# A change to a kernel

A Trainium2 kernel in raw Bass. Each change is traced through the code before it is run; then its result is given, and at the end why.

## The inputs

From the reference program:

~~~python
kernel_name = 'mk_early_fusion_d2_tok_img1024_r4_7502e7'
~~~

The reference program's inputs, by name, type and shape:

~~~text
x: float32 [32, 3, 224, 224]
txt: float32 [32, 77, 256]
L0_tok_W: float32 [768, 256]
L0_attn_Wq: float32 [1024, 256]
L0_attn_Wk: float32 [256, 256]
L0_attn_Wv: float32 [256, 256]
L0_attn_Wo: float32 [256, 1024]
L0_ffn_U1: float32 [256, 64]
L0_ffn_V1: float32 [64, 1024]
L0_ffn_b1: float32 [1024]
L0_ffn_U2: float32 [1024, 64]
L0_ffn_V2: float32 [64, 256]
L0_ffn_b2: float32 [256]
L1_attn_Wq: float32 [16, 256, 16]
L1_attn_Wk: float32 [16, 256, 16]
L1_attn_Wv: float32 [16, 256, 16]
L1_attn_gn_weight: float32 [256]
L1_attn_gn_bias: float32 [256]
L1_attn_Wout: float32 [256, 256]
L1_ffn_gate_w: float32 [256, 8]
L1_ffn_gate_b: float32 [8]
L1_ffn_expert_w: float32 [8, 256, 512]
L1_ffn_expert_b: float32 [8, 512]
L1_ffn_out_w: float32 [512, 256]
L1_ffn_out_b: float32 [256]
~~~

## The kernel

This version passes the check below. Parts that the changes do not touch are left out, as marked.

~~~python
import concourse.bass as bass
import numpy as np
from concourse import mybir
from contextlib import ExitStack
F32 = mybir.dt.float32
F32R = mybir.dt.float32r
U32 = mybir.dt.uint32
ALU = mybir.AluOpType
ACT = mybir.ActivationFunctionType
B, IMG_TOK, TXT_TOK, D = 32, 196, 77, 256
S = IMG_TOK + TXT_TOK
SP = S + 1
P = 128
CH = [(0, 128), (128, 128), (256, S - 256)]
PATCH_F = 768
FK = PATCH_F // P
NH, NKV, HD = 16, 4, 64
CAP = 30.0
D_FF, RANK = 1024, 64
MF = D_FF // P
RP = 8
NE, EH = 8, 512
# ... lines 23 to 26 left out
TW = S + 1 - 256
def build(nc, xT, txt, consts, w, out):
    ctx = ExitStack()
    with ctx:
        def sb(name, shape, dt=F32):
            return ctx.enter_context(nc.sbuf_tensor(name, shape, dt))
        def sem(name):
            return ctx.enter_context(nc.semaphore(name))
# ... lines 35 to 41 left out
        wq = halves("wq", [P, 2, NH * HD])
        wk = halves("wk", [P, 2, 2 * NKV * HD])
        wv = halves("wv", [P, 2, NKV * HD])
        wo = halves("wo", [P, 8, D])
        u1 = halves("u1", [P, 2, P])
        v1 = halves("v1", [P, D_FF])
        rwq = halves("rwq", [P, 2, D])
        rwk = halves("rwk", [P, 2, D])
# ... lines 50 to 57 left out
        wout = sb("wout", [P, 2, D])
# ... lines 59 to 65 left out
        tmask = sb("tmask", [CH[2][1], TW])
# ... lines 67 to 73 left out
        banks = ctx.enter_context(nc.psum_tensor("banks", [P, 8, 512], F32))
        psum = [banks[:, n, :] for n in range(8)]
        S_BANK, O_BANK, D_BANK, Y = psum[0:2], psum[2], psum[3], psum[4:8]
        QKV_BANK = [psum[0], psum[1], Y[0], Y[3]]
        def three(x, w):
            return ((x[0], w[0]), (x[0], w[1]), (x[1], w[0]))
        stage1 = ExitStack()
        with stage1:
            def sb1(name, shape, dt=F32):
                return stage1.enter_context(nc.sbuf_tensor(name, shape, dt))
# ... lines 84 to 119 left out
            def _(sp):
# ... lines 121 to 133 left out
            def _(pool):
# ... lines 135 to 148 left out
            def _(pe):
                pe.wait_ge(w_lo, 1)
                def embed(i, k, reuse):
# ... lines 152 to 156 left out
                    for t, (x, y, f) in enumerate(pairs):
                        mm = nc.tensor.matmul(psum[k][:, 0:D], x[:, k % 2, f, :], y[:, f, :], start=(t == 0), stop=(t == len(pairs) - 1))
# ... lines 159 to 166 left out
                for n in range(2 * NE):
# ... lines 168 to 171 left out
                    for t in range(4):
                        mm = nc.tensor.matmul(psum[n % 4][:, 0:D], ewT[:, e % 2, t, kd * P:(kd + 1) * P], ow[:, t, :],
                                              start=(t == 0), stop=(t == 3))
                    mm.then_inc(fuse_ps, 1)
                for t in range(4):
                    mm = nc.tensor.matmul(psum[4][0:NE, 0:D], ebT[:, t, :], ow[:, t, :], start=(t == 0), stop=(t == 3))
                mm.then_inc(fuse_ps, 1)
            @block.vector
            def _(dve):
# ... lines 181 to 215 left out
            def _(act):
# ... lines 217 to 256 left out
        with stage2:
            def sb2(name, shape, dt=F32):
                return stage2.enter_context(nc.sbuf_tensor(name, shape, dt))
            def sem2(name):
                return stage2.enter_context(nc.semaphore(name))
            h_in = sb2("h_in", [P, 3, D])
            h = sb2("h", [P, 3, D])
            h_out = sb2("h_out", [P, 3, D])
            st = {n: sb2(f"ln_st{n}", [P, 3, 6]) for n in (1, 2, 3)}
            mv = {n: sb2(f"ln_mv{n}", [P, 3, 2]) for n in (1, 2, 3)}
            ve = {n: sb2(f"ln_ve{n}", [P, 3]) for n in (1, 2, 3)}
            rs = {n: sb2(f"ln_rs{n}", [P, 3]) for n in (1, 2, 3)}
            xn = {n: sb2(f"xn{n}", [P, 3, D]) if n == 2 else h_in for n in (1, 2)}
            xt = {n: (sb2(f"xt_hi{n}", [P, 2, SP], F32R), sb2(f"xt_lo{n}", [P, 2, SP], F32R)) for n in (1, 2)}
            xn[3], xt[3] = xn[2], xt[2]
            qt = (sb2("qt_hi", [P, 8, SP], F32R), sb2("qt_lo", [P, 8, SP], F32R))
            kt = (sb2("kt_hi", [P, NKV, SP], F32R), sb2("kt_lo", [P, NKV, SP], F32R))
# ... lines 274 to 280 stand in the diff
            pt = sb2("pt", [P, SP], F32R)
            gelu = sb2("gelu", [P, MF, SP])
            qf = sb2("qf", [P, SP])
            rq = sb2("rq", [P, 2, 2, SP])
            rk = sb2("rk", [P, 2, SP])
            rkt = sb2("rkt", [P, 2, D])
            rv = sb2("rv", [P, 3, RP, 2, 32])
            state = sb2("state", [P, 4, P])
            rs_sb = [sb2("rs_sb", [P, 4, 2, 2, P]),
                     gelu[:, :, :].rearrange("p m t -> p (m t)")[:, 0:16 * P].rearrange("p (r m e q) -> p r m e q", r=4, m=2, e=2)]
            ct = sb2("ct", [P, 2, SP])
            gst = sb2("gst", [P, 2, 6])
            gmv = sb2("gmv", [P, 2, 2])
            gsq = sb2("gsq", [P, 2])
            gm = sb2("gm", [P, 2, 2])
# ... lines 296 to 300 left out
            gms = sb2("gms", [P, 2])
            gbi = sb2("gbi", [P, 2])
            zeroed = sem2("zeroed")
            hin_in = sem2("hin_in")
            h_in_dma = sem2("h_in_dma")
            hout_dma = sem2("hout_dma")
            ln_mv = {n: sem2(f"ln_mv_done{n}") for n in (1, 2, 3)}
            ln_rs = {n: sem2(f"ln_rs_done{n}") for n in (1, 2, 3)}
            xn_done = {n: sem2(f"xn_done{n}") for n in (1, 2, 3)}
            xt_ps = {n: sem2(f"xt_ps{n}") for n in (1, 2, 3)}
            xt_act = {n: sem2(f"xt_act{n}") for n in (1, 2, 3)}
            xt_dve = {n: sem2(f"xt_dve{n}") for n in (1, 2, 3)}
            oproj_ps, att_added = sem2("oproj_ps"), sem2("att_added")
            qkv_ps, qk_hi, qk_lo, v_saved = (sem2(n) for n in ("qkv_ps", "qk_hi", "qk_lo", "v_saved"))
# ... lines 315 to 320 stand in the diff
            qf_ps, qf_saved = sem2("qf_ps"), sem2("qf_saved")
            b2_added, ffo_ps, ffn_added = sem2("b2_added"), sem2("ffo_ps"), sem2("ffn_added")
            rq_ps, rq_saved = sem2("rq_ps"), sem2("rq_saved")
            rk_ps, rk_saved = sem2("rk_ps"), sem2("rk_saved")
            rv_ps, rv_saved = sem2("rv_ps"), sem2("rv_saved")
            rkt_ps, rkt_saved = sem2("rkt_ps"), sem2("rkt_saved")
            state_ps, state_saved = sem2("state_ps"), sem2("state_saved")
            rs_ps, rs_masked = sem2("rs_ps"), sem2("rs_masked")
            rpv_ps, ct_saved = sem2("rpv_ps"), sem2("ct_saved")
            gn_ps, gn_dve, gn_pool, cn_done = sem2("gn_ps"), sem2("gn_dve"), sem2("gn_pool"), sem2("cn_done")
            wo_ps, ret_added = sem2("wo_ps"), sem2("ret_added")
            XT_BANK = {1: 6, 2: 4, 3: 5}
# ... lines 333 to 342 stand in the diff
            def turns(eng, turn):
                turn(0, False, True)
                turn(1, True, True)
# ... lines 346 to 350 left out
            def _(sp):
                def load(dst, n, s):
# ... lines 353 to 355 left out
                    sp.dma_start(dst[:, 0, :], h_img[bass.ds(r, P), :]).then_inc(s, 16)
                    sp.dma_start(dst[0:k, 1, :], h_img[bass.ds(r + P, k), :]).then_inc(s, 16)
                    sp.dma_start(dst[k:P, 1, :], txt[bass.ds(t, P - k), :]).then_inc(s, 16)
                    sp.dma_start(dst[0:CH[2][1], 2, :], txt[bass.ds(t + P - k, CH[2][1]), :]).then_inc(s, 16)
                def turn(i, prev, nxt):
# ... lines 361 to 368 left out
                    else:
                        sp.wait_ge(ret_added, 3 * (i - 1) + 3)
                        store(i - 1)
                def store(n):
                    sp.dma_start(h_ret[bass.ds(n * S, 2 * P), :].rearrange("(c p) d -> p c d", p=P), h_out[:, 0:2, :])\
                        .then_inc(hout_dma, 16)
                    sp.dma_start(h_ret[bass.ds(n * S + 2 * P, CH[2][1]), :], h_out[0:CH[2][1], 2, :]).then_inc(hout_dma, 16)
# ... lines 376 to 379 left out
            def _(pool):
                def ln_pow(n, e):
                    pool.wait_ge(ln_mv[n], 3 * e + 3)
                    nc.gpsimd.tensor_tensor(ve[n][:, :], mv[n][:, :, 1], eps[:, :], ALU.add).then_inc(ln_rs[n], 1)
                    pool.wait_ge(ln_rs[n], 2 * e + 1)
                    nc.gpsimd.tensor_tensor(rs[n][:, :], ve[n][:, :], half[:, :], ALU.pow).then_inc(ln_rs[n], 1)
# ... lines 386 to 402 stand in the diff
                            pool.wait_ge(xn_done[2], 3 * a + 3)
                            nc.gpsimd.tensor_tensor(h[:, 0:2, :], h[:, 0:2, :], b2[:, None, :].to_broadcast([P, 2, D]), ALU.add)\
                                .then_inc(b2_added, 1)
                            nc.gpsimd.tensor_tensor(h[0:CH[2][1], 2, :], h[0:CH[2][1], 2, :], b2[0:CH[2][1], :], ALU.add)\
                                .then_inc(b2_added, 1)
                        if hh == 3 and nxt:
# ... lines 409 to 421 stand in the diff
                        .then_inc(ot_lo, 1)
                pool.wait_ge(zeroed, ZEROED)
                ln_pow(1, 0)
                turns(pool, turn)
            @block.scalar
            def _(act):
                def ln_evac(n, e):
                    act.wait_ge(xt_ps[n], e + 1)
                    nc.scalar.activation(xt[n][0][:, :, 0:S], banks[:, XT_BANK[n]:XT_BANK[n] + 2, 0:S], ACT.Copy).then_inc(xt_act[n], 1)
# ... lines 431 to 449 stand in the diff
                            if hh >= 4:
                                act.wait_ge(pv_ps, NH * i + hh - 3)
                            nc.scalar.activation(probs[:, hh % 4, :], S_BANK[hh % 2][:, 0:420], ACT.Tanh,
# ... lines 453 to 479 stand in the diff
                        for m in range(4 * hh - 8, 4 * hh - 4):
# ... lines 481 to 489 stand in the diff
                                cp = nc.scalar.activation(
# ... lines 491 to 498 stand in the diff
                                             ACT.Copy).then_inc(ct_saved, 1)
                    if hh == 14:
                        act.wait_ge(gn_dve, 12 * a + 12)
                        for m in range(2):
                            nc.scalar.activation(ct[:, m, 0:S], ct[:, m, 0:S], ACT.Identity,
                                                 scale=gsc[:, m:m + 1], bias=gbi[:, m:m + 1]).then_inc(cn_done, 1)
                act.wait_ge(zeroed, ZEROED)
                ln_evac(1, 0)
                turns(act, turn)
            @block.vector
            def _(dve):
                for t in [x[:, :, S:SP].bitcast(F32) for n in (1, 2) for x in xt[n]] + [
                          rv[:, :, :, :, :], mv[1][:, :, :], mv[2][:, :, :], mv[3][:, :, :], ct[:, :, :]]:
                    nc.vector.memset(t, 0.0).then_inc(zeroed, 1)
                nc.vector.memset(v[:, :, :, :], 1.0).then_inc(zeroed, 1)
                def ln_stats(n, e, src):
                    for c, (_, r) in enumerate(CH):
                        nc.vector.bn_stats(st[n][0:r, c, :], src[0:r, c, :])
                    dve.drain()
                    for c, (_, r) in enumerate(CH):
                        nc.vector.bn_aggr(mv[n][0:r, c, :], st[n][0:r, c, :]).then_inc(ln_mv[n], 1)
                def ln_apply(n, e, src):
                    dve.wait_ge(ln_rs[n], 2 * e + 2)
                    for c, (_, r) in enumerate(CH):
                        nc.vector.tensor_scalar(xn[n][0:r, c, :], src[0:r, c, :], mv[n][0:r, c, 0:1], rs[n][0:r, c:c + 1],
                                                ALU.subtract, ALU.mult).then_inc(xn_done[n], 1)
                def ln_evac(n, e):
                    dve.wait_ge(xt_act[n], e + 1)
                    nc.vector.tensor_tensor(xt[n][1][:, :, 0:S], banks[:, XT_BANK[n]:XT_BANK[n] + 2, 0:S],
                                            xt[n][0][:, :, 0:S].bitcast(F32), ALU.subtract).then_inc(xt_dve[n], 1)
# ... lines 529 to 588 stand in the diff
                                nc.vector.tensor_tensor(rq[:, m, e, :], RQ_BANK[m][:, 0:SP], dec_q[:, m, e, :], ALU.mult)\
                                    .then_inc(rq_saved, 1)
# ... lines 591 to 601 stand in the diff
                    for u in RS_AT.get(hh, ()):
                        dve.wait_ge(rs_ps, 9 * a + u + 1)
                        c = u // 4
                        n = CH[c][1]
                        if u == 8:
                            dve.wait_ge(rpv_ps, 3 * a + 1)
                            nc.vector.tensor_tensor(
                                rs_sb[0][0:n].rearrange("p r m e q -> p (r m e) q")[:, :, 0:n], RS_BANK(u)[0:n, 0:16 * n].rearrange("p (h q) -> p h q", q=n),
                                tri[0:n, None, 0:n].to_broadcast([n, NH, n]), ALU.mult).then_inc(rs_masked, 1)
                        else:
# ... lines 612 to 618 stand in the diff
                            nc.vector.bn_stats(gst[:, m, :], ct[:, m, 0:S]).then_inc(gn_dve, 1)
                        dve.drain()
                        for m in range(2):
                            nc.vector.bn_aggr(gmv[:, m, :], gst[:, m, :]).then_inc(gn_dve, 1)
                        dve.wait_ge(gn_dve, g + 4)
# ... lines 624 to 629 stand in the diff
                        nc.vector.tensor_tensor(gmm[:, :], gm[:, :, 0], gm[:, :, 0], ALU.mult).then_inc(gn_dve, 1)
                        dve.wait_ge(gn_dve, g + 8)
                        nc.vector.tensor_tensor(gvar[:, :], gm[:, :, 1], gmm[:, :], ALU.subtract).then_inc(gn_dve, 1)
                        dve.wait_ge(gn_pool, 2 * a + 2)
                        nc.vector.tensor_tensor(gsc[:, :], grs[:, :], gnw[:, :], ALU.mult).then_inc(gn_dve, 1)
                        dve.wait_ge(gn_dve, g + 10)
                        nc.vector.tensor_tensor(gms[:, :], gm[:, :, 0], gsc[:, :], ALU.mult).then_inc(gn_dve, 1)
                        dve.wait_ge(gn_dve, g + 11)
                        nc.vector.tensor_tensor(gbi[:, :], gnb[:, :], gms[:, :], ALU.subtract).then_inc(gn_dve, 1)
                    if hh == 15:
                        if not isinstance(a, int) or a > 0:
                            dve.wait_ge(hout_dma, 32 * a)
                        for c, (_, r) in enumerate(CH):
                            dve.wait_ge(wo_ps, 3 * a + c + 1)
                            nc.vector.tensor_tensor(h_out[0:r, c, :], Y[1 + c][0:r, 0:D], h[0:r, c, :], ALU.add).then_inc(ret_added, 1)
# ... lines 645 to 651 left out
            def _(pe):
                mm = nc.tensor.matmul
                def ln_transpose(n, e):
                    pe.wait_ge(xn_done[n], 3 * e + 3)
                    for k in range(2):
                        for c, (t, r) in enumerate(CH):
                            last = nc.tensor.transpose(psum[XT_BANK[n] + k][:, t:t + r], xn[n][0:r, c, k * P:(k + 1) * P], ident[0:r, 0:r])
                    last.then_inc(xt_ps[n], 1)
                def xt_ready(n, e):
                    pe.wait_ge(xt_dve[n], e + 1)
                def project(dst, pairs):
                    for t, (x, y) in enumerate(pairs):
                        last = mm(dst, x, y, start=(t == 0), stop=(t == len(pairs) - 1))
                    return last
                def features(dst, weight, cols, x):
                    return project(dst, [(w[:, k, cols[0]:cols[1]], y[:, k, :]) for k in range(2) for w, y in three(weight, x)])
                def tokens(dst, x, t, r, weight):
                    return project(dst, [(y[:, k, t:t + r], w[:, k, :]) for k in range(2) for y, w in three(x, weight)])
                def scores(i, hh):
                    g, j, s = hh // 4, hh // 2, 64 * (hh % 2)
# ... lines 672 to 677 stand in the diff
                    g, odd = hh // 4, hh % 2
# ... lines 679 to 685 stand in the diff
                        right = (probs[:, hh % 4, 0:SP], probs[:, hh % 4, SP:420], tail_p[:, hh % 2, hh // 2, :])[c]
                        last = mm(psum[2 + odd][:, t:SP], left, right, start=(c == 0), stop=(c == 2))
                    last.then_inc(pv_ps, 1)
                def turn(i, prev, nxt):
# ... lines 690 to 718 stand in the diff
                            s = 64 * (hh % 2)
                            last = project(psum[2 + hh % 2][0:r, hh // 2 * TW:(hh // 2 + 1) * TW],
# ... lines 721 to 763 stand in the diff
                            else:
                                pe.wait_ge(rk_saved, 2 * a + 1)
                            tokens(RV_BANK[c][0:r, 0:D], xt[3], t, r, rwv).then_inc(rv_ps, 1)
                        for c in range(2):
                            if c == 0:
                                pe.wait_ge(rk_saved, 2 * a + 2)
                            else:
# ... lines 771 to 777 stand in the diff
                            for m in range(2):
                                n = 2 * c + m
                                last = mm(Y[0][:, n * P:(n + 1) * P], rkt[:, c, m * P:(m + 1) * P], heads_of(c, m), start=True, stop=True)
                        last.then_inc(state_ps, 1)
                    for u in RS_AT.get(hh, ()):
# ... lines 783 to 787 left out
                        t, r = CH[c]
                        pairs = [pr + 4 * m for pr in range(4) for m in range(2)] if u == 8 else (u % 4, u % 4 + 4)
                        for n, pr in enumerate(pairs):
                            m, q = pr // 4, 32 * (pr % 4)
                            if n in (2, 4, 6):
                                pe.drain()
# ... lines 794 to 821 stand in the diff
                        pe.wait_ge(state_saved, a + 1)
                    else:
                        pe.wait_ge(ct_saved, 3 * a + c)
                    pe.wait_ge(rs_masked, 9 * a + (4, 8, 9)[c])
                    for m in range(2):
                        o = m * D
                        for cc in range(c):
                            for e in range(2):
                                mm(Y[0][:, o:o + r], state[:, 2 * cc + m, :], rq[:, m, e, t:t + r],
                                   start=(cc == 0 and e == 0), stop=False, skip_group_check=True)
                        for q in range(4):
                            pr = 4 * m + q
                            for e in range(2):
                                last = mm(Y[0][32 * q:32 * q + 32, o:o + r], rv[0:r, c, pr, e, :], rs_sb[c % 2][0:r, q, m, e, 0:r],
                                          start=(c == 0 and e == 0), stop=(e == 1), skip_group_check=True)
                    last.then_inc(rpv_ps, 1)
# ... lines 838 to 841 left out
        with stage3:
            def sb3(name, shape, dt=F32):
                return stage3.enter_context(nc.sbuf_tensor(name, shape, dt))
            def sem3(name):
                return stage3.enter_context(nc.semaphore(name))
# ... lines 847 to 871 left out
            XB, LB, HB, BB, EBK = psum[0], psum[1], psum[2], psum[3], psum[4:8]
# ... lines 873 to 875 left out
            def _(sp):
# ... lines 877 to 889 left out
            def _(pool):
# ... lines 891 to 900 left out
            def _(act):
# ... lines 902 to 923 left out
            def _(dve):
# ... lines 925 to 929 left out
                def normalise(n, k, r):
                    dve.wait_ge(e_rs, 2 * n + 2)
                    nc.vector.tensor_scalar(exn[0:r, k, :], eh[0:r, k, :], emv[0:r, k, 0:1], ers[0:r, k:k + 1],
                                            ALU.subtract, ALU.mult).then_inc(e_xn, 1)
# ... lines 934 to 988 left out
            def _(pe):
                mm = nc.tensor.matmul
                def turn_x(n, k, r):
                    pe.wait_ge(e_xn, n + 1)
                    for kk in range(2):
                        last = nc.tensor.transpose(XB[:, kk * P:kk * P + r], exn[0:r, k, kk * P:(kk + 1) * P], ident[0:r, 0:r])
                    last.then_inc(ext_ps, 1)
                def logits(n, k, r):
# ... lines 997 to 999 left out
                    for t, (x, g, kk) in enumerate(terms):
                        last = mm(LB[0:r, 0:NE], x[:, k, kk, 0:r], g[:, kk, :], start=(t == 0), stop=(t == 7))
# ... lines 1002 to 1007 left out
                def experts(n, k, r, q):
# ... lines 1009 to 1011 left out
                    for t, (x, g, kk) in enumerate(terms):
                        last = mm(EBK[q][0:r, :], x[:, k, kk, 0:r], g[:, kk, 2 * q:2 * q + 2, :], start=(t == 0), stop=(t == 5))
# ... lines 1014 to 1049 left out
        "wq": tiles(g["L0_attn_Wq"].T), "wk": tiles(np.concatenate([wkT, wkT], 2).reshape(D, 2 * NKV * HD)),
        "wv": tiles(g["L0_attn_Wv"].T), "wo": tiles(g["L0_attn_Wo"].T),
# ... lines 1052 to 1054 left out
        "rwq": tiles(heads(g["L1_attn_Wq"])), "rwk": tiles(heads(g["L1_attn_Wk"])), "rwv": tiles(heads(g["L1_attn_Wv"])),
        "gnw": g["L1_attn_gn_weight"].reshape(2, P).T, "gnb": g["L1_attn_gn_bias"].reshape(2, P).T,
        "wout": tiles(g["L1_attn_Wout"]), "gate_w": tiles(g["L1_ffn_gate_w"]),
# ... lines 1058 to 1094 left out
~~~

## The check

Each version is built for the chip and then run in the instruction-level simulator with its race detector on. The run must end, and the outputs must be finite and agree with the reference within bounds. A version can fail by a data race, a semaphore race, a deadlock, NaN or inf, wrong values, a read of memory that it has not written, or a refusal by the build. The simulator fills memory that was never written with NaN and refuses most reads of bytes that still belong to an earlier tile. The race detector takes semaphore waits and drains, with what follows from them, as order. Queue order serves between TensorE's matmuls and transposes, except in the row-tile case below; on another engine it does not order a compute instruction's write after an earlier compute instruction's read, whatever the distance. It also counts as data races, when nothing orders them, two engines on one PSUM bank and 32-partition quadrant, reads included; two matmuls from different row tiles of one tiling mode into one bank and quadrant; and two Pool instructions in which different Q7 cores both read or both write the same 16 partitions, the cores being counted from each operand's start partition. A wait on an engine's compute instruction covers its earlier compute instructions. Most reads of SBUF or PSUM bytes last written under another tensor's name are refused, padding included.

## Change 1, to the kernel above

~~~diff
--- before.py
+++ after.py
@@ -274,7 +274,7 @@
             v = sb2("v", [P, 3, 2 * NKV + 1, HD])
             probs = sb2("probs", [P, 4, 420])
             tail_p = sb2("tail_p", [CH[2][1], 2, NH // 2, TW])
-            den = sb2("den", [P, SP])
+            den = sb2("den", [P, 2, SP])
             ot_f = sb2("ot_f", [P, 2, SP])
             ot = (sb2("ot_hi", [P, 8, SP], F32R), sb2("ot_lo", [P, 8, SP], F32R))
             pt_hi = sb2("pt_hi", [P, SP], F32R)
@@ -315,6 +315,7 @@
             tail_ps, tail_act, tail_done = sem2("tail_ps"), sem2("tail_act"), sem2("tail_done")
             score_ps, cap_done, exp_done, prob_done = (sem2(n) for n in ("score_ps", "cap_done", "exp_done", "prob_done"))
             pv_ps, den_saved, inv_done = sem2("pv_ps"), sem2("den_saved"), sem2("inv_done")
+            pv_saved = sem2("pv_saved")
             ot_done, ot_hi, ot_lo = sem2("ot_done"), sem2("ot_hi_done"), sem2("ot_lo_done")
             p_ps, p_hi, p_saved = sem2("p_ps"), sem2("p_hi"), sem2("p_saved")
             ff_ps, gelu_done = sem2("ff_ps"), sem2("gelu_done")
@@ -333,10 +334,10 @@
             RV_BANK = (Y[3], Y[0], Y[1])
             def qkv_bank(u):
                 return QKV_BANK[u % 4]
-            OP_BANK = (Y[1], Y[2], Y[0])
+            OP_BANK = (Y[1][:, 0:D], Y[2][:, 0:D], Y[2][:, D:2 * D])
             ZEROED = 10
             RQ_BANK, RK_BANK, RKT_BANK = (Y[3], Y[0]), (Y[1], Y[2]), (Y[2], Y[3])
-            RS_AT = {9: (0, 1), 10: (2, 3), 11: (4, 5), 12: (6, 7, 8)}
+            RS_AT = {8: (0, 1), 9: (2, 3), 10: (4, 5), 11: (6, 7, 8)}
             def RS_BANK(u):
                 return Y[1 + u % 3]
             block = stage2.enter_context(nc.Block())
@@ -386,17 +387,19 @@
                 def turn(i, prev, nxt):
                     a = i - 1
                     if prev:
+                        attention_lo(a, 7)
                         ln_pow(2, a)
-                    if nxt is not None:
-                        pool.wait_ge(tail_act, 2 * i + 2)
-                        nc.gpsimd.tensor_tensor(tail_p[:, :, :, :].rearrange("p e h q -> p (e h) q"),
-                                                tail_p[:, :, :, :].rearrange("p e h q -> p (e h) q"),
-                                                tmask[:, None, :].to_broadcast([CH[2][1], NH, TW]), ALU.mult).then_inc(tail_done, 1)
                     for hh in range(NH):
                         if nxt is not None:
                             pool.wait_ge(exp_done, NH * i + hh + 1)
                             nc.gpsimd.tensor_tensor(probs[:, hh % 4, 0:W0], probs[:, hh % 4, 0:W0], pmask[:, :], ALU.mult)\
                                 .then_inc(prob_done, 1)
+                            if hh == 0:
+                                pool.wait_ge(tail_act, 2 * i + 2)
+                                nc.gpsimd.tensor_tensor(tail_p[:, :, :, :].rearrange("p e h q -> p (e h) q"),
+                                                        tail_p[:, :, :, :].rearrange("p e h q -> p (e h) q"),
+                                                        tmask[:, None, :].to_broadcast([CH[2][1], NH, TW]), ALU.mult)\
+                                    .then_inc(tail_done, 1)
                             if hh % 2 and hh >= 3:
                                 attention_lo(i, hh // 2 - 1)
                         if hh == 1 and prev:
@@ -409,13 +412,11 @@
                             ln_pow(1, i + 1)
                         if hh == 5 and prev:
                             ln_pow(3, a)
-                        if hh == 14 and prev:
+                        if hh == 13 and prev:
                             pool.wait_ge(gn_dve, 12 * a + 9)
                             nc.gpsimd.tensor_tensor(gve[:, :], gvar[:, :], eps[:, 0:2], ALU.add).then_inc(gn_pool, 1)
                             pool.wait_ge(gn_pool, 2 * a + 1)
                             nc.gpsimd.tensor_tensor(grs[:, :], gve[:, :], half[:, 0:2], ALU.pow).then_inc(gn_pool, 1)
-                    if nxt is not None:
-                        attention_lo(i, 7)
                 def attention_lo(i, j):
                     pool.wait_ge(ot_hi, 8 * i + j + 1)
                     nc.gpsimd.tensor_tensor(ot[1][:, j, :], ot_f[:, j % 2, :], ot[0][:, j, :].bitcast(F32), ALU.subtract)\
@@ -431,19 +432,19 @@
                 def turn(i, prev, nxt):
                     a = i - 1
                     if nxt is not None:
-                        for u in range(12):
+                        for u in range(15):
                             act.wait_ge(qkv_ps, 15 * i + u + 1)
-                            dst = qt[0][:, u, :] if u < 8 else kt[0][:, u - 8, :]
-                            nc.scalar.activation(dst, qkv_bank(u)[:, 0:SP], ACT.Copy).then_inc(qk_hi, 1)
-                        for c, (_, r) in enumerate(CH):
-                            act.wait_ge(qkv_ps, 15 * i + 13 + c)
-                            nc.scalar.activation(v[0:r, c, 1::2, :], qkv_bank(12 + c)[0:r, 0:NKV * HD].rearrange("p (g d) -> p g d", g=NKV),
-                                                 ACT.Copy).then_inc(v_saved, 1)
-                        act.wait_ge(tail_ps, i + 1)
-                        nc.scalar.activation(tail_p[:, :, :, :], banks[0:CH[2][1], 2:4, 0:NH // 2 * TW].rearrange("p e (h q) -> p e h q", q=TW),
-                                             ACT.Tanh, scale=HD ** -0.5 / CAP).then_inc(tail_act, 1)
-                        act.wait_ge(tail_act, 2 * i + 1)
-                        nc.scalar.activation(tail_p[:, :, :, :], tail_p[:, :, :, :], ACT.Exp, scale=CAP).then_inc(tail_act, 1)
+                            if 8 <= u < 11:
+                                r = CH[u - 8][1]
+                                nc.scalar.activation(v[0:r, u - 8, 1::2, :], qkv_bank(u)[0:r, 0:NKV * HD].rearrange("p (g d) -> p g d", g=NKV),
+                                                     ACT.Copy).then_inc(v_saved, 1)
+                            else:
+                                dst = qt[0][:, u, :] if u < 8 else kt[0][:, u - 11, :]
+                                nc.scalar.activation(dst, qkv_bank(u)[:, 0:SP], ACT.Copy).then_inc(qk_hi, 1)
+                            if u == 3 and prev:
+                                attention_hi(a, 7)
+                    else:
+                        attention_hi(a, 7)
                     for hh in range(NH):
                         if nxt is not None:
                             act.wait_ge(score_ps, NH * i + hh + 1)
@@ -453,27 +454,37 @@
                                                  scale=HD ** -0.5 / CAP).then_inc(cap_done, 1)
                             act.wait_ge(cap_done, NH * i + hh + 1)
                             nc.scalar.activation(probs[:, hh % 4, :], probs[:, hh % 4, :], ACT.Exp, scale=CAP).then_inc(exp_done, 1)
-                            if hh % 2 == 0 and hh:
-                                denominators(i, hh // 2 - 1)
+                            if hh == 0:
+                                act.wait_ge(tail_ps, i + 1)
+                                nc.scalar.activation(tail_p[:, :, :, :], banks[0:CH[2][1], 2:4, 0:NH // 2 * TW].rearrange("p e (h q) -> p e h q", q=TW),
+                                                     ACT.Tanh, scale=HD ** -0.5 / CAP).then_inc(tail_act, 1)
+                                act.wait_ge(tail_act, 2 * i + 1)
+                                nc.scalar.activation(tail_p[:, :, :, :], tail_p[:, :, :, :], ACT.Exp, scale=CAP).then_inc(tail_act, 1)
+                            elif hh % 2 == 0:
+                                pair_out(i, hh // 2 - 1)
                             if hh % 2 and hh >= 3:
                                 attention_hi(i, hh // 2 - 1)
                         if prev:
                             rest(hh, a)
-                        if hh == 6 and nxt:
+                        if hh == 5 and nxt:
                             ln_evac(1, i + 1)
                     if nxt is not None:
-                        denominators(i, 7)
-                        attention_hi(i, 7)
-                def denominators(i, j):
+                        pair_out(i, 7)
+                def pair_out(i, j):
                     act.wait_ge(pv_ps, NH * i + 2 * j + 2)
-                    nc.scalar.activation(den[0:64, :], O_BANK[64:128, 0:SP], ACT.Copy)
-                    nc.scalar.activation(den[64:128, :], D_BANK[0:64, 0:SP], ACT.Copy).then_inc(den_saved, 1)
+                    if j >= 2 or not isinstance(i, int) or i > 0:
+                        act.wait_ge(ot_lo, 8 * i + j - 1)
+                    nc.scalar.activation(den[0:64, j % 2, :], O_BANK[64:128, 0:SP], ACT.Copy)
+                    nc.scalar.activation(den[64:128, j % 2, :], D_BANK[0:64, 0:SP], ACT.Copy).then_inc(den_saved, 1)
+                    nc.scalar.activation(ot_f[0:64, j % 2, :], O_BANK[0:64, 0:SP], ACT.Copy)
+                    nc.scalar.activation(ot_f[64:128, j % 2, :], D_BANK[64:128, 0:SP], ACT.Copy).then_inc(pv_saved, 1)
                 def attention_hi(i, j):
                     act.wait_ge(ot_done, 8 * i + j + 1)
                     nc.scalar.activation(ot[0][:, j, :], ot_f[:, j % 2, :], ACT.Copy).then_inc(ot_hi, 1)
                 def rest(hh, a):
+                    if hh == 0:
+                        ln_evac(2, a)
                     if hh == 1:
-                        ln_evac(2, a)
                         act.wait_ge(p_ps, a + 1)
                         nc.scalar.activation(pt_hi[:, :], Y[2][:, 0:SP], ACT.Copy).then_inc(p_hi, 1)
                     if hh in (2, 3):
@@ -481,9 +492,9 @@
                             act.wait_ge(ff_ps, MF * a + m + 1)
                             nc.scalar.activation(gelu[:, m, :], Y[(3 + m) % 4][:, 0:SP], ACT.Gelu_apprx_tanh,
                                                  bias=b1[:, m:m + 1]).then_inc(gelu_done, 1)
+                    if hh == 6:
+                        ln_evac(3, a)
                     if hh == 7:
-                        ln_evac(3, a)
-                    if hh == 8:
                         for c, (_, n) in enumerate(CH):
                             act.wait_ge(rv_ps, 3 * a + c + 1)
                             for e in range(2):
@@ -491,8 +502,8 @@
                                     rv[0:n, c, :, e, 16 * e:16 * e + 16],
                                     RV_BANK[c][0:n, 0:D].rearrange("p (r e d) -> p r e d", e=2, d=16)[:, :, e, :], ACT.Copy)
                             cp.then_inc(rv_saved, 1)
-                    if hh in (11, 12, 13):
-                        c = hh - 11
+                    if hh in (10, 11, 12):
+                        c = hh - 10
                         t, n = CH[c]
                         act.wait_ge(rpv_ps, 3 * a + c + 1)
                         nc.scalar.activation(ct[:, :, t:t + n], Y[0][:, :].rearrange("p (m q) -> p m q", m=2)[:, :, 0:n],
@@ -529,60 +540,70 @@
                 def turn(i, prev, nxt):
                     a = i - 1
                     if nxt is not None:
-                        for u in range(12):
+                        for u in range(8):
                             dve.wait_ge(qk_hi, 12 * i + u + 1)
-                            n, t = (u, qt) if u < 8 else (u - 8, kt)
-                            nc.vector.tensor_tensor(t[1][:, n, :], qkv_bank(u)[:, 0:SP], t[0][:, n, :].bitcast(F32), ALU.subtract)\
+                            nc.vector.tensor_tensor(qt[1][:, u, :], qkv_bank(u)[:, 0:SP], qt[0][:, u, :].bitcast(F32), ALU.subtract)\
                                 .then_inc(qk_lo, 1)
                     if prev:
                         dve.wait_ge(h_in_dma, 64 * a + 64)
                         for c, (_, r) in enumerate(CH):
                             dve.wait_ge(oproj_ps, 3 * a + c + 1)
-                            nc.vector.tensor_tensor(h[0:r, c, :], OP_BANK[c][0:r, 0:D], h[0:r, c, :], ALU.add).then_inc(att_added, 1)
+                            nc.vector.tensor_tensor(h[0:r, c, :], OP_BANK[c][0:r, :], h[0:r, c, :], ALU.add).then_inc(att_added, 1)
                         dve.wait_ge(att_added, 3 * a + 3)
                         ln_stats(2, a, h)
+                    if nxt is not None:
+                        for u in range(4):
+                            dve.wait_ge(qk_hi, 12 * i + u + 9)
+                            nc.vector.tensor_tensor(kt[1][:, u, :], qkv_bank(11 + u)[:, 0:SP], kt[0][:, u, :].bitcast(F32), ALU.subtract)\
+                                .then_inc(qk_lo, 1)
+                    if prev:
                         ln_apply(2, a, h)
                     for hh in range(NH):
                         if prev:
-                            rest(hh, a)
+                            rest_first(hh, a)
+                        if nxt is not None and hh % 2 == 0 and hh:
+                            normalise(i, hh // 2 - 1)
                         if nxt:
                             if hh == 3:
                                 dve.wait_ge(hin_in, 64 * (i + 1) + 64)
                                 ln_stats(1, i + 1, h_in)
                             if hh == 4:
                                 ln_apply(1, i + 1, h_in)
-                            if hh == 6:
+                            if hh == 5:
                                 ln_evac(1, i + 1)
-                        if nxt is not None and hh % 2:
-                            j = hh // 2
-                            dve.wait_ge(den_saved, 8 * i + j + 1)
-                            nc.vector.reciprocal(den[:, :], den[:, :]).then_inc(inv_done, 1)
-                            if j >= 2:
-                                dve.wait_ge(ot_lo, 8 * i + j - 1)
-                            dve.wait_ge(inv_done, 8 * i + j + 1)
-                            nc.vector.tensor_tensor(ot_f[0:64, j % 2, :], O_BANK[0:64, 0:SP], den[0:64, :], ALU.mult)
-                            nc.vector.tensor_tensor(ot_f[64:128, j % 2, :], D_BANK[64:128, 0:SP], den[64:128, :], ALU.mult)\
-                                .then_inc(ot_done, 1)
+                        if prev:
+                            rest(hh, a)
+                    if nxt is not None:
+                        normalise(i, 7)
+                def normalise(i, j):
+                    dve.wait_ge(den_saved, 8 * i + j + 1)
+                    nc.vector.reciprocal(den[:, j % 2, :], den[:, j % 2, :]).then_inc(inv_done, 1)
+                    dve.wait_ge(pv_saved, 8 * i + j + 1)
+                    dve.wait_ge(inv_done, 8 * i + j + 1)
+                    nc.vector.tensor_tensor(ot_f[:, j % 2, :], ot_f[:, j % 2, :], den[:, j % 2, :], ALU.mult).then_inc(ot_done, 1)
+                def rest_first(hh, a):
+                    if hh == 0:
+                        ln_evac(2, a)
+                    if hh == 4:
+                        dve.wait_ge(qf_ps, a + 1)
+                        nc.vector.tensor_copy(qf[:, :], Y[3][:, 0:SP]).then_inc(qf_saved, 1)
+                    if hh == 6:
+                        ln_evac(3, a)
                 def rest(hh, a):
                     if hh == 1:
-                        ln_evac(2, a)
                         dve.wait_ge(p_hi, a + 1)
                         nc.vector.scalar_tensor_tensor(out=pt[:, :], in0=pt_hi[:, :].bitcast(F32), scalar=lower[:, 0:1],
                                                        in1=Y[2][:, 0:SP], op0=ALU.mult, op1=ALU.add).then_inc(p_saved, 1)
                     if hh == 4:
-                        dve.wait_ge(qf_ps, a + 1)
-                        nc.vector.tensor_copy(qf[:, :], Y[3][:, 0:SP]).then_inc(qf_saved, 1)
-                    if hh == 5:
                         dve.wait_ge(b2_added, 2 * a + 2)
                         for c, (_, r) in enumerate(CH):
                             dve.wait_ge(ffo_ps, 3 * a + c + 1)
                             nc.vector.tensor_tensor(h[0:r, c, :], Y[c][0:r, 0:D], h[0:r, c, :], ALU.add).then_inc(ffn_added, 1)
                         dve.wait_ge(ffn_added, 3 * a + 3)
                         ln_stats(3, a, h)
-                    if hh == 6:
+                    if hh == 5:
                         ln_apply(3, a, h)
                     if hh == 7:
-                        ln_evac(3, a)
                         for m in range(2):
                             dve.wait_ge(rq_ps, 2 * a + m + 1)
                             for e in range(2):
@@ -591,11 +612,10 @@
                         for m in range(2):
                             dve.wait_ge(rk_ps, 2 * a + m + 1)
                             nc.vector.tensor_tensor(rk[:, m, :], RK_BANK[m][:, 0:SP], dec_k[:, m, :], ALU.mult).then_inc(rk_saved, 1)
-                    if hh == 8:
                         for c in range(2):
                             dve.wait_ge(rkt_ps, 2 * a + c + 1)
                             nc.vector.tensor_tensor(rkt[:, c, :], RKT_BANK[c][:, 0:D], dec_kt[:, c, :], ALU.mult).then_inc(rkt_saved, 1)
-                    if hh == 9:
+                    if hh == 8:
                         dve.wait_ge(state_ps, a + 1)
                         nc.vector.tensor_tensor(state[:, :, :], Y[0][:, :].rearrange("p (n q) -> p n q", n=4),
                                                 blockdiag[:, None, :].to_broadcast([P, 4, P]), ALU.mult).then_inc(state_saved, 1)
@@ -612,7 +632,7 @@
                             nc.vector.tensor_tensor(
                                 rs_sb[c][:, u % 4, :, :, :], RS_BANK(u)[:, :].rearrange("p (m e q) -> p m e q", m=2, e=2),
                                 tri[:, None, None, :].to_broadcast([P, 2, 2, P]), ALU.mult).then_inc(rs_masked, 1)
-                    if hh == 14:
+                    if hh == 12:
                         g = 12 * a
                         dve.wait_ge(ct_saved, 3 * a + 3)
                         for m in range(2):
@@ -624,6 +644,8 @@
                         nc.vector.tensor_tensor(gsq[:, :], gmv[:, :, 0], gmv[:, :, 0], ALU.mult).then_inc(gn_dve, 1)
                         dve.wait_ge(gn_dve, g + 5)
                         nc.vector.tensor_tensor(gmv[:, :, 1], gsq[:, :], gmv[:, :, 1], ALU.add).then_inc(gn_dve, 1)
+                    if hh == 13:
+                        g = 12 * a
                         dve.wait_ge(gn_ps, a + 1)
                         nc.vector.tensor_copy(gm[:, :, :], Y[0][:, 0:4].rearrange("p (m s) -> p m s", m=2)).then_inc(gn_dve, 1)
                         dve.wait_ge(gn_dve, g + 7)
@@ -672,6 +694,8 @@
                     if hh >= 2:
                         pe.wait_ge(cap_done, NH * i + hh - 1)
                     project(S_BANK[hh % 2][:, 0:SP], [(k[s:s + 64, g, 0:P], q[s:s + 64, j, :]) for k, q in three(kt, qt)])
+                    if hh == 0:
+                        pe.wait_ge(qk_lo, 12 * i + 12)
                     project(S_BANK[hh % 2][:, SP:420], [(k[s:s + 64, g, P:2 * P], q[s:s + 64, j, P:SP]) for k, q in three(kt, qt)])\
                         .then_inc(score_ps, 1)
                 def weighted(i, hh):
@@ -679,7 +703,7 @@
                     if hh == 0:
                         pe.wait_ge(tail_done, i + 1)
                     elif not odd:
-                        pe.wait_ge(ot_done, 8 * i + hh // 2)
+                        pe.wait_ge(pv_saved, 8 * i + hh // 2)
                     pe.wait_ge(prob_done, NH * i + hh + 1)
                     for c, (t, r) in enumerate(CH):
                         left = v[0:r, c, 2 * g + 1 - odd:2 * g + 3 - odd, :]
@@ -690,29 +714,19 @@
                     a = i - 1
                     if nxt is not None:
                         xt_ready(1, i)
-                        for u in range(15):
-                            if u >= 4:
-                                pe.wait_ge(qk_lo, 12 * i + u - 3)
-                            if u == 2 and (not isinstance(i, int) or i > 1):
-                                pe.wait_ge(ret_added, 3 * a)
-                            if u < 8:
-                                last = features(qkv_bank(u)[:, 0:SP], wq, (u * P, (u + 1) * P), xt[1])
-                            elif u < 12:
-                                last = features(qkv_bank(u)[:, 0:SP], wk, ((u - 8) * P, (u - 7) * P), xt[1])
-                            else:
-                                t, r = CH[u - 12]
-                                last = tokens(qkv_bank(u)[0:r, 0:NKV * HD], xt[1], t, r, wv)
-                            last.then_inc(qkv_ps, 1)
-                        pe.wait_ge(qk_lo, 12 * i + 12)
-                        pe.wait_ge(v_saved, 3 * i + 3)
+                        for u in range(8):
+                            unit(i, u, a)
                     if prev:
                         pe.wait_ge(ot_lo, 8 * a + 8)
                         if nxt is None:
                             pe.wait_ge(ret_added, 3 * a)
                         for c, (t, r) in enumerate(CH):
-                            project(OP_BANK[c][0:r, 0:D], [(o[:, j, t:t + r], w[:, j, :]) for j in range(8) for o, w in three(ot, wo)])\
+                            project(OP_BANK[c][0:r, :], [(o[:, j, t:t + r], w[:, j, :]) for j in range(8) for o, w in three(ot, wo)])\
                                 .then_inc(oproj_ps, 1)
                     if nxt is not None:
+                        for u in range(8, 15):
+                            unit(i, u, a)
+                        pe.wait_ge(qk_lo, 12 * i + 10)
                         scores(i, 0)
                         t, r = CH[2]
                         for hh in range(NH):
@@ -721,43 +735,76 @@
                                            [(k[s:s + 64, hh // 4, t:t + r], q[s:s + 64, hh // 2, t:SP]) for k, q in three(kt, qt)])
                         last.then_inc(tail_ps, 1)
                     for hh in range(NH):
+                        if prev:
+                            before(hh, a, nxt)
+                        if hh == 5 and nxt:
+                            if prev:
+                                pe.wait_ge(ffn_added, 3 * a + 3)
+                            ln_transpose(1, i + 1)
                         if nxt is not None and hh < NH - 1:
                             scores(i, hh + 1)
                         if prev:
                             rest(hh, a)
-                        if hh == 6 and nxt:
-                            if prev:
-                                pe.wait_ge(ffn_added, 3 * a + 3)
-                            ln_transpose(1, i + 1)
-                        if hh == 7 and prev:
-                            if nxt:
-                                xt_ready(1, i + 1)
-                            retention_in(a)
                         if nxt is not None:
                             weighted(i, hh)
-                def rest(hh, a):
-                    if hh == 1:
+                        if prev:
+                            after(hh, a)
+                def unit(i, u, a):
+                    if 4 <= u < 12:
+                        pe.wait_ge(qk_lo, 12 * i + u - 3)
+                    elif u >= 12:
+                        pe.wait_ge(v_saved, 3 * i + u - 11)
+                    if u == 2 and (not isinstance(i, int) or i > 1):
+                        pe.wait_ge(ret_added, 3 * a)
+                    if u < 8:
+                        last = features(qkv_bank(u)[:, 0:SP], wq, (u * P, (u + 1) * P), xt[1])
+                    elif u < 11:
+                        t, r = CH[u - 8]
+                        last = tokens(qkv_bank(u)[0:r, 0:NKV * HD], xt[1], t, r, wv)
+                    else:
+                        last = features(qkv_bank(u)[:, 0:SP], wk, ((u - 11) * P, (u - 10) * P), xt[1])
+                    last.then_inc(qkv_ps, 1)
+                def before(hh, a, nxt):
+                    if hh == 0:
                         ln_transpose(2, a)
+                    if hh == 6:
+                        if nxt:
+                            xt_ready(1, a + 2)
+                        ln_transpose(3, a)
+                def after(hh, a):
+                    if hh == 0:
                         xt_ready(2, a)
                         features(Y[2][:, 0:SP], u1, (0, P), xt[2]).then_inc(p_ps, 1)
-                    if hh in (2, 3):
-                        if hh == 2:
-                            pe.wait_ge(p_saved, a + 1)
-                        for m in range(4 * hh - 8, 4 * hh - 4):
-                            if m >= 4:
-                                pe.wait_ge(gelu_done, MF * a + m - 3)
-                            project(Y[(3 + m) % 4][:, 0:SP], [(w[:, m * P:(m + 1) * P], pt[:, :]) for w in v1]).then_inc(ff_ps, 1)
-                    if hh == 4:
+                    if hh == 3:
                         pe.wait_ge(gelu_done, MF * a + MF)
                         for m in range(MF):
                             s = 64 * (m % 2)
                             last = mm(Y[3][s:s + 64, 0:SP], u2[:, m, :], gelu[:, m, :], start=(m < 2), stop=(m >= MF - 2))
                         last.then_inc(qf_ps, 1)
-                    if hh == 5:
+                    if hh == 6:
+                        xt_ready(3, a)
+                        for bank, weight, s in ((RQ_BANK, rwq, rq_ps), (RK_BANK, rwk, rk_ps)):
+                            for m in range(2):
+                                features(bank[m][:, 0:SP], weight, (m * P, (m + 1) * P), xt[3]).then_inc(s, 1)
+                    if hh == 14:
+                        pe.wait_ge(cn_done, 2 * a + 2)
+                        for c, (t, r) in enumerate(CH):
+                            for m in range(2):
+                                last = mm(Y[1 + c][0:r, 0:D], ct[:, m, t:t + r], wout[:, m, :], start=(m == 0), stop=(m == 1))
+                            last.then_inc(wo_ps, 1)
+                def rest(hh, a):
+                    if hh in (1, 2):
+                        if hh == 1:
+                            pe.wait_ge(p_saved, a + 1)
+                        for m in range(4 * hh - 4, 4 * hh):
+                            if m >= 4:
+                                pe.wait_ge(gelu_done, MF * a + m - 3)
+                            project(Y[(3 + m) % 4][:, 0:SP], [(w[:, m * P:(m + 1) * P], pt[:, :]) for w in v1]).then_inc(ff_ps, 1)
+                    if hh == 4:
                         pe.wait_ge(qf_saved, a + 1)
                         for c, (t, r) in enumerate(CH):
                             mm(Y[c][0:r, 0:D], qf[:, t:t + r], v2[:, :], start=True, stop=True).then_inc(ffo_ps, 1)
-                    if hh == 8:
+                    if hh == 7:
                         for c, (t, r) in enumerate(CH):
                             if c < 2:
                                 pe.wait_ge(rq_saved, 4 * a + 2 * c + 2)
@@ -771,7 +818,7 @@
                                 pe.wait_ge(rv_saved, 3 * a + 1)
                             t, r = CH[c]
                             tokens(RKT_BANK[c][0:r, 0:D], xt[3], t, r, rwk).then_inc(rkt_ps, 1)
-                    if hh == 9:
+                    if hh == 8:
                         pe.wait_ge(rkt_saved, 2 * a + 2)
                         pe.wait_ge(rv_saved, 3 * a + 3)
                         for c in range(2):
@@ -794,28 +841,16 @@
                             last = mm(RS_BANK(u)[0:r, 2 * r * n:2 * r * (n + 1)].rearrange("p (e q) -> p e q", e=2),
                                       rk[q:q + 32, m, t:t + r], rq[q:q + 32, m, :, t:t + r], start=True, stop=True)
                         last.then_inc(rs_ps, 1)
-                    if hh in (11, 12, 13):
-                        retained(hh - 11, a)
-                    if hh == 14:
+                    if hh in (10, 11, 12):
+                        retained(hh - 10, a)
+                    if hh == 13:
                         pe.wait_ge(ct_saved, 3 * a + 3)
                         pe.wait_ge(gn_dve, 12 * a + 6)
                         mm(Y[0][:, 0:4], headavg[:, :], gmv[:, :, :].rearrange("p m s -> p (m s)"), start=True, stop=True)\
                             .then_inc(gn_ps, 1)
-                    if hh == 15:
-                        pe.wait_ge(cn_done, 2 * a + 2)
-                        for c, (t, r) in enumerate(CH):
-                            for m in range(2):
-                                last = mm(Y[1 + c][0:r, 0:D], ct[:, m, t:t + r], wout[:, m, :], start=(m == 0), stop=(m == 1))
-                            last.then_inc(wo_ps, 1)
                 def heads_of(c, m):
                     full = rv[:, c, 4 * m:4 * m + 4, :, :].rearrange("p r e d -> p r (e d)")
                     return bass.AP(full.tensor, full.offset, [list(full.ap[0]), [64, 4], [48, 2], [1, 16]])
-                def retention_in(a):
-                    ln_transpose(3, a)
-                    xt_ready(3, a)
-                    for bank, weight, s in ((RQ_BANK, rwq, rq_ps), (RK_BANK, rwk, rk_ps)):
-                        for m in range(2):
-                            features(bank[m][:, 0:SP], weight, (m * P, (m + 1) * P), xt[3]).then_inc(s, 1)
                 def retained(c, a):
                     t, r = CH[c]
                     if c == 0:
~~~

### Trace

1. Hunks in order.
   - `den` becomes `[P, 2, SP]`; new semaphore `pv_saved`.
   - `OP_BANK` becomes `(Y[1][:, 0:D], Y[2][:, 0:D], Y[2][:, D:2 * D])`; `RS_AT` moves one head earlier.
   - Pool: `attention_lo(a, 7)` moves to the start of the next turn; the `tail_p` mask moves into hh 0; group-norm work moves to hh 13.
   - ScalarE: the unit order becomes q 0-7, v 8-10, k 11-14; `attention_hi(a, 7)` moves to u 3; tail work moves into hh 0; `pair_out` fills `den` and `ot_f`.
   - VectorE: the q loop is split from the k loop, with the o-projection adds between; `normalise` replaces the old odd-head block; the rest steps shift.
   - TensorE: waits change in `scores` and `weighted`; new `unit`, `before`, `after`; the rest steps shift.

2. `den` growth. 274 × 4 = 1096 more bytes per partition, which is small. The slot index is `j % 2`.

3. QKV bank reuse with the new unit order. The banks are psum0, psum1, Y0, Y3 by `u % 4`. Unit 4 needs unit 0 read: `12 * i + u - 3` gives 1, the first `qk_lo`. Unit 8 asks for 5 (unit 4). Unit 11 asks for 8 (unit 7). Unit 12 asks `v_saved` for 1, the v copy of unit 8, and unit 14 asks for 3 (unit 10). Each count matches the last reader of its bank.

4. Is `scores(i, 0)` early? It writes psum0 after `qk_lo, 12 * i + 10`. The k units are 11, 12, 13, 14 and count 9, 10, 11, 12. Unit 12 sits in psum0, so count 10 frees it, and count 9 gives `kt` group 0. The second half waits for 12 before it signals, and the tail matmuls (all groups) and `scores(i, 1)` in psum1 come after that wait on the same queue. Closed by `pe.wait_ge(qk_lo, 12 * i + 12)`.

5. Could the tail matmuls write psum2 and psum3 while `pair_out(a, 7)` still reads them? TensorE has passed `pe.wait_ge(ot_lo, 8 * a + 8)`. That increment follows `ot_hi`, then `ot_done` of `normalise(a, 7)`, which waits for `pv_saved`. The chain covers the reads.

6. `pair_out` and `normalise`. For j = 0, 1 in turn 0 the slots are fresh. For j = 2, `act.wait_ge(ot_lo, 8 * i + j - 1)` asks for 1, the Pool's read of slot 0, which itself lies after the multiply reading `den` slot 0. For turn 1, j = 0 asks for 7 and j = 1 for 8, the former users of those slots. `normalise` waits for `den_saved`, `pv_saved` and `inv_done`, each once per pair. `weighted` at even heads waits for `pv_saved, 8 * i + hh // 2`: hh 2 wants 1, so both PSUM banks have been read. Nothing is open here.

7. Does turn 0 deadlock? ScalarE at hh 0 serves `score_ps` 1, then waits for `tail_ps`, which TensorE issues before its head loop. Pool makes `prob_done` 1, then `tail_done`; `weighted(0, 0)` needs both. At hh 2, `pair_out(0, 0)` needs `pv_ps` 2, and TensorE reaches `weighted(0, 1)` with only `cap_done` and `prob_done` of earlier heads. At hh 3 `attention_hi` needs `ot_done` 1, given by VectorE at hh 2. At hh 5 TensorE transposes before `scores(6)`, needing `xn_done`, which VectorE gives at hh 4; ScalarE needs only score 6, issued at hh 4, before it reaches `ln_evac`. Turn 0 proceeds on the printed lines.

8. Does turn 1 reach the o-projection? ScalarE at u 3 runs `attention_hi(0, 7)`; its `ot_done` 8 comes from `normalise(0, 7)` at the end of VectorE's turn 0. Pool then runs `attention_lo(0, 7)` and `ot_lo` reaches 8. TensorE finishes units 0-7, whose `qk_lo` needs go only to 4, and passes its wait.

9. The o-projection now uses two banks. `OP_BANK[1]` is `Y[2][:, 0:D]` and `OP_BANK[2]` is `Y[2][:, D:2 * D]`: both are psum6, columns 0-255 and 256-511. The chunk sizes are 128, 128 and 273 - 256 = 17. TensorE issues, without a wait between chunks, `project(OP_BANK[c][0:r, :], ...).then_inc(oproj_ps, 1)`. Each chunk is 8 × 3 = 24 matmuls.

10. Is the c = 1 read held until c = 2 is written? VectorE runs `dve.wait_ge(oproj_ps, 3 * a + c + 1)`, so with a = 0 and c = 1 it waits for 2, which the last matmul of chunk 1 gives. It then reads psum6, partitions 0-127, columns 0-255. Meanwhile TensorE goes on to the 24 matmuls of chunk 2 into psum6, partitions 0-16, columns 256-511. Both touch bank 6, quadrant 0.

11. Does another wait order them? The earlier waits of VectorE in this turn are the q loop's `qk_hi`, `h_in_dma` and `oproj_ps` 1; none covers the third chunk. TensorE has no wait on `att_added` before chunk 2. So neither order is enforced. The disjoint columns do not help: the Trainium skill's PSUM page says two engines on the same bank and 32-partition quadrant collide even at different addresses, and that a guard must go by bank and quadrant. Before the change the third chunk was in Y[0], a separate bank, so the per-chunk wait sufficed.

12. Does `start=True` of chunk 2 also spoil the sum of chunk 1? It clears the written-bits of psum6 quadrant 0 but not its data, and chunk 1 is already complete. No value fault comes from that; the fault is the concurrent access.

13. Remaining places, briefly. `ln_transpose(2, a)` writes psum4 and psum5 after `xn_done[2]`, behind `att_added` and, on VectorE, behind the k subtractions that read psum4. `before` at hh 6 writes psum5 and psum6, gated by `xn_done[3]` after `ffn_added`. RQ_BANK includes Y[3], last used by `ln_transpose(1, i + 1)`, and `xt_ready(1, a + 2)` guards it.

14. Weighing. Turn 0 shows no fault on the printed lines, and turn 1 is reachable without a deadlock. The first thing met is the unordered pair in psum6: the VectorE read of chunk 1 against the TensorE writes of chunk 2. No semaphore orders it on any schedule, and the race check counts bank and quadrant. The forecast is a data race through a PSUM bank conflict.

Verdict before the run: it fails with a data race (chance of passing: 4 in 100).

### Result

The version failed with a data race.

~~~text
PsumBankConflict: PSUM bank conflict (core 0): DVE READ(banks) and the earlier PE WRITE(banks) both use PSUM bank 6, partitions 0-31, and nothing orders them: the earlier instruction is PE instruction #1360 and engine DVE is only synchronized with PE instructions through #1340.
Prior Instruction I-3848 :  PE Matmult out=[dt.float32@banks_set+3328:[[4096, 17], [1, 256]]] in=[dt.float32r@wo_lo_set+1536:[[2048, 128], [1, 256]], dt.float32r@ot_hi_set+1900:[[2192, 128], [1, 17]]] start_tensor_calc=False stop_tensor_calc=False tile_size=(128, 32) tile_position=(0, 0) 
Current Instruction I-2618 : DVE TensorTensor wait:S[oproj_ps]>=2 out=[dt.float32@h_set+256:[[768, 128], [1, 256]]] in=[dt.float32@banks_set+3072:[[4096, 128], [1, 256]], dt.float32@h_set+256:[[768, 128], [1, 256]]] op=AluOpType.add  update:S[att_added]++1
~~~

## Trying a fix

Steps 9 to 11 found it: PE #1360 is chunk 2's write (17 partitions, bank 6, offset 3328), the DVE read is chunk 1's (offset 3072), released by `oproj_ps` >= 2. Chunk 1's add must await count 3. Returning chunk 2 to `Y[0]` would collide with units 6 and 10.

~~~diff
--- before.py
+++ after.py
@@ -548,5 +548,5 @@
                         dve.wait_ge(h_in_dma, 64 * a + 64)
                         for c, (_, r) in enumerate(CH):
-                            dve.wait_ge(oproj_ps, 3 * a + c + 1)
+                            dve.wait_ge(oproj_ps, 3 * a + (1, 3, 3)[c])
                             nc.vector.tensor_tensor(h[0:r, c, :], OP_BANK[c][0:r, :], h[0:r, c, :], ALU.add).then_inc(att_added, 1)
                         dve.wait_ge(att_added, 3 * a + 3)
~~~

Chunk 0 sits alone in psum5 and keeps count 1. Chunks 1 and 2 are read only after the third increment, when all writes to psum6 are complete. Chunk 2 waits for nothing from the adds, so the stronger wait closes no cycle, and `start=True` leaves chunk 1's finished data intact. The later bank reuses recount cleanly on the printed lines. The main risk is a second fault in the reordered turn, hidden until now, perhaps around a left-out wait. Chance of passing: 85 in 100.

The patched version passed the check.

The run confirms that with count 3 the add of chunk 1 no longer meets chunk 2's writes, and the second fault that the try named as a risk did not show; the patched version was not run on a chip. The patch cures the fault and keeps the whole change. It gives up the overlap of chunk 1's add with chunk 2's matmuls. A TensorE wait on `att_added` before chunk 2 is another place, but it would hold TensorE.

## Why change 1 failed

The Trainium skill's PSUM page gives the rule: two engines need an order per bank and 32-partition quadrant, disjoint columns or not. Before the change chunk 2 lay in `Y[0]`, so a wait per chunk was enough. A chip could be harmed: nothing keeps the two accesses apart, and the page measures such overlap as `PSUM_COLLISION` with wrong reads. This kernel was not run on one.

The trace in hindsight. The forecast was right. Steps 9 to 11 decided it, and they hold: two chunks in one bank, a wait that covers the first alone, and TensorE free to go on. Step 12's claim that the later `start=True` leaves chunk 1's data intact agrees with the PSUM page. Step 7 goes wrong in one detail: before `ln_evac` at hh 5 ScalarE needs more than score 6. It also waits there for `pv_ps` 2 and, in `attention_hi(0, 1)`, for `ot_done` 2. TensorE gives the first at hh 1 and VectorE gives the second at hh 4, so the conclusion of step 7 stands. The patched version, which changes one wait count, settles the doubts that steps 3 to 8 and 13 closed, as far as the check goes. Steps 9 to 11 rested on no left-out lines; the freedom from deadlock in steps 7 and 8 also needs the loads behind `hin_in`, and VectorE reaches the adds only after those behind `h_in_dma`; the calls of both are in left-out lines.

To carry over. When a change packs two outputs with separate completion counts into one PSUM bank, check that the reader of the first also waits for the writes of the second, that those writes wait for that read, or that the two use different 32-partition quadrants; disjoint columns give no protection.
